# A change to a kernel

A Trainium2 kernel in raw Bass. Each change is traced through the code before it is run; then its result is given, and at the end why.

## The inputs

From the reference program:

~~~python
kernel_name = 'mk_seq_postln_d1_jaxref_r8_4daf74'
~~~

The reference program's inputs, by name, type and shape:

~~~text
L0_attn_x: float32 [16, 256, 128]
L0_attn_w_norm_in: float32 [128]
L0_attn_conv_w: float32 [128, 4]
L0_attn_conv_b: float32 [128]
L0_attn_wq: float32 [128, 512]
L0_attn_wk: float32 [128, 512]
L0_attn_wv: float32 [128, 1024]
L0_attn_w_out: float32 [1024, 128]
L0_attn_w_spike: float32 [128, 512]
L0_attn_w_au: float32 [128, 64]
L0_attn_b_au: float32 [64]
L0_attn_w_ad: float32 [64, 512]
L0_attn_b_ad: float32 [512]
L0_attn_alpha_spike: float32 [1, 8, 64]
L0_attn_w_beta: float32 [128, 8]
L0_attn_b_beta: float32 [8]
L0_attn_beta_spike: float32 [1, 8, 64]
L0_attn_w_hn: float32 [8, 128]
L0_attn_w_u1: float32 [128, 64]
L0_attn_b_u1: float32 [64]
L0_attn_w_u2: float32 [64, 128]
L0_attn_b_u2: float32 [128]
L0_attn_w_ffn: float32 [128]
L0_attn_w_ff1: float32 [128, 512]
L0_attn_w_ff3: float32 [128, 512]
L0_attn_w_ff2: float32 [512, 128]
L0_ffn_centroids: float32 [8, 128]
L0_ffn_ln_g: float32 [8, 128]
L0_ffn_ln_b: float32 [8, 128]
L0_ffn_w1: float32 [8, 512, 128]
L0_ffn_b1: float32 [8, 512]
L0_ffn_w2: float32 [8, 128, 512]
L0_ffn_b2: float32 [8, 128]
~~~

## The kernel

This version passes the check below. Parts that the changes do not touch are left out, as marked.

~~~python
from contextlib import ExitStack
import concourse.bass as bass
from concourse import mybir
F32 = mybir.dt.float32
BF16 = mybir.dt.bfloat16
I32 = mybir.dt.int32
ALU = mybir.AluOpType
ACT = mybir.ActivationFunctionType
AX = mybir.AxisListType
P = 128
NB, NT, D = 16, 256, 128
H, DK, DV = 8, 64, 128
HP = H // 2
CH = 32
NC = NT // CH
TOK = NB * CH
NG = TOK // P
GB = P // CH
UN = HP * NG * 2
R = 64
# ... lines 21 to 29 left out
LMAX = 20.0
# ... lines 31 to 36 stand in the diff
MT = NT32 + E - 1
# ... lines 38 to 46 left out
RW = 2 * D + 2
ZFILL = 16
class Signal:
    def __init__(self, sem, per, start=0):
        self.sem, self.per, self.start = sem, per, start
    def at(self, c, n, back=0):
        return c.loop * self.per + (n + self.start + (c.plus - back) * self.per)
class Bank:
    def __init__(self, tensor, full, drained, fills):
        self.t, self.fills = tensor, list(fills)
        self.full = Signal(full, len(self.fills))
        self.drained = Signal(drained, len(self.fills), 1)
    def filled(self, c, fill, back=0):
        return self.full.at(c, self.fills.index(fill) + 1, back)
    def emptied(self, c, fill, back=0):
        return self.drained.at(c, self.fills.index(fill) + 1, back)
    def freed(self, c, fill):
        return self.drained.at(c, self.fills.index(fill))
    def on(self, tensor):
        other = Bank.__new__(Bank)
        other.t, other.fills, other.full, other.drained = tensor, self.fills, self.full, self.drained
# ... lines 68 to 83 left out
def later(c):
    return looped(c) or c.plus > 0
# ... lines 86 to 88 left out
def build(nc, a, out):
    top = ExitStack()
    with top:
        sem = lambda name: top.enter_context(nc.semaphore(name))
# ... lines 93 to 95 left out
        slot_d = nc.dram_tensor("slot_d", (E * SLOTS, RW), F32, kind="Internal").ap()
        zeroed = sem("slots_zeroed")
        hd = Head(nc, sem, kept, slot_d, zeroed)
# ... lines 99 to 109 left out
        self.ident, self.meanw = sb("ident", [P, P]), sb("meanw", [P, P])
# ... lines 111 to 114 left out
        self.ones, self.before = sb("ones", [P, P], BF16), sb("before", [P, P], BF16)
# ... lines 116 to 118 left out
        self.aff, self.ea, self.ohw = sb("aff", [P, NG, E]), sb("ea", [P, NG, E]), sb("ohw", [P, NG, E])
# ... lines 120 to 122 left out
        self.oh, self.rank = self.oh_t[:, :, :], self.rank_t[:, :]
# ... lines 124 to 127 left out
        sig = lambda name, per, start=0: Signal(sem(name), per, start)
# ... lines 129 to 142 left out
        self.rows, self.ranks = bank("head_rows", ["ff"]), bank("head_ranks", ["rank"])
    def put(self, a, b, rows, ranks, **room):
        other = HeadRoom()
        other.hd, other.a, other.b = self, self.a.on(a), self.b.on(b)
        other.rows, other.ranks = self.rows.on(rows), self.ranks.on(ranks)
        other.x, other.zu, other.tu, other.gate, other.y1 = (room[n] for n in ("x", "zu", "tu", "gate", "y1"))
        other.sq, other.rs, other.h2, other.th = room["sq"], room["rs"], room["h2"], room["th"]
        other.hid, other.xsum, other.xl_t = room["hid"], room["xsum"], room["xl_t"]
        other.xl, other.xh = self.xl, self.xh
        return other
# ... lines 153 to 160 left out
def fill(pe, c, b, name, lhs, rhs, settle, rows=P):
# ... lines 162 to 164 left out
def head_on_tensor(pe, c, w, stage, settle=lambda: None):
    hd = w.hd
# ... lines 167 to 180 left out
        pe.wait_ge(w.rows.drained.sem, w.rows.freed(c, "ff"))
# ... lines 182 to 192 left out
        pe.wait_ge(w.a.drained.sem, w.a.freed(c, "xt"))
# ... lines 194 to 198 left out
        pe.wait_ge(w.a.drained.sem, w.a.emptied(c, "xt"))
        pe.wait_ge(w.b.drained.sem, w.b.freed(c, "aff"))
# ... lines 201 to 206 left out
        pe.wait_ge(w.ranks.drained.sem, w.ranks.freed(c, "rank"))
# ... lines 208 to 214 left out
    hd = w.hd
# ... lines 216 to 240 left out
        act.wait_ge(w.a.full.sem, w.a.filled(c, "xt"))
# ... lines 242 to 245 left out
def head_on_vector(dve, c, w, stage, settle=lambda: None):
    hd = w.hd
# ... lines 248 to 278 left out
        dve.wait_ge(w.rows.full.sem, w.rows.filled(c, "ff"))
# ... lines 280 to 297 left out
        dve.wait_ge(w.rows.drained.sem, w.rows.emptied(c, "ff"))
# ... lines 299 to 306 left out
        dve.wait_ge(w.b.full.sem, w.b.filled(c, "aff"))
        dve.tensor_copy(hd.aff[:, :, :].rearrange("p g e -> p (g e)"), w.b.t[:, 0:NG * E]).then_inc(w.b.drained.sem, 1)
        dve.wait_ge(w.b.drained.sem, w.b.emptied(c, "aff"))
# ... lines 310 to 342 left out
        dve.wait_ge(b.full.sem, b.filled(c, "rank"))
# ... lines 344 to 346 left out
        dve.wait_ge(b.drained.sem, b.emptied(c, "rank"))
# ... lines 348 to 354 left out
def head_on_pool(pool, c, w, stage, settle=lambda: None):
    hd = w.hd
# ... lines 357 to 367 left out
def attention(nc, a, hd, slot_d, zeroed, ctx, sb, sem):
# ... lines 369 to 383 left out
    ident = hd.ident
# ... lines 385 to 393 left out
    xt, xsq = sb("xt", [P, TOK]), sb("xsq", [P, TOK])
# ... lines 395 to 403 left out
    yt = sb("yt", [P, 8, P])
    kq = sb("kq", [P, 2, 2, TOK])
# ... lines 406 to 414 left out
    tu = kq[:, 0, :, :].rearrange("p m (i j) -> p (m i) j", j=CH)
    stat = sb("stat", [P, UN * 4 + UN])
    logit, beta = sb("logit", [P, UN]), sb("beta", [P, UN])
    act_n, nrm, inv = sb("act_n", [P, UN]), sb("nrm", [P, 2, UN]), sb("inv", [P, 2, UN])
    sqn = sb("sqn", [P, 2, UN])
    cvec, q2 = sb("cvec", [P, UN]), sb("q2", [P, UN])
# ... lines 421 to 426 stand in the diff
    sums = kqsq[0][0:16, :]
    unit_rows = [t[:, 2 * j:2 * j + 2, :].rearrange("p h v -> p (h v)") for t in (nv, ysq) for j in range(2)]
    yss, yr = sb("yss", [P, H]), sb("yr", [P, H])
    attn = hd.attn
    psum = [ctx.enter_context(nc.psum_tensor(f"ps{i}", [P, 512], F32)) for i in range(8)]
    def bank(i, name, fills):
        return Bank(psum[i], sem(f"{name}_full"), sem(f"{name}_drained"), fills)
    front = ["ms", "au", "sd0", "sd1", "sd2", "sd3"] + [f"{n}{p}" for p in range(HP) for n in ("ab", "cnt")] + ["beta"]
# ... lines 435 to 449 stand in the diff
    bv = bank(5, "value", values_turned)
    bd = [bank(6 + j, f"delta{j}", of_pairs(("leaf", "cross")[j]) + of_tiles("d")[:-1]) for j in range(2)]
# ... lines 452 to 458 stand in the diff
    bank_of = {f: b for b in front_banks + main_banks for f in b.fills if f[0] != "d" and f != "last"}
    sig = lambda name, per: Signal(sem(name), per)
# ... lines 461 to 474 left out
    l_ready, g_ready, hv_ready = sig("l_ready", 1), sig("g_ready", 1), sig("hv_ready", 1)
# ... lines 476 to 485 left out
    a_stored, na_loaded = sig("a_stored", 16), sig("na_loaded", 64)
    tu_cleared, tri_step, tri_done = sig("tu_cleared", 1), sem("tri_step"), sig("tri_done", 1)
    u_stored = sig("u_stored", 16)
# ... lines 489 to 495 stand in the diff
    loads = [
        (wau[:, :], a["w_au"]), (wsd[:, :], a["w_spike"]), (bau[:, :], a["b_au"].unsqueeze(1)),
# ... lines 498 to 518 left out
    def iterations(eng, first, body, finish=lambda c: None, late=lambda: None):
        first(Chunk(0))
        late()
        body(Chunk(0), Chunk(0, 1), None)
        for n in range(1, NC - 1):
            body(Chunk(0, n), Chunk(0, n + 1), Chunk(0, n - 1))
        body(Chunk(0, NC - 1), None, Chunk(0, NC - 2))
        finish(Chunk(0, NC - 1))
# ... lines 527 to 540 left out
        def settle(c):
            if looped(c):
                sp_e.sem_inc(passed_sp, 1)
# ... lines 544 to 580 left out
    def _(pool):
# ... lines 582 to 604 left out
        def settle(c):
            if looped(c):
                pool.sem_inc(passed_pool, 1)
# ... lines 608 to 612 left out
        def differences(c, p):
            g3 = mem[:, p, :, :].rearrange("p b t -> p (b t)")
            for dst, span, anchor in ((dleaf, LEAF, LEAF // 2 - 1), (dpair, BLK, LEAF - 1),
                                      (dblk, CH, BLK - 1), (dend, CH, CH - 1)):
                v = g3.rearrange("p (n t) -> p n t", t=span)
                i = pool.tensor_tensor(dst[:, p % 2, :].rearrange("p (n t) -> p n t", t=span), v,
# ... lines 619 to 629 stand in the diff
            pool.wait_ge(h_ready.sem, h_ready.at(c, 1))
            settle(now)
            pool.tensor_copy(hv[:, :], h[:, :]).then_inc(hv_ready.sem, 1)
# ... lines 633 to 638 stand in the diff
                differences(c, p)
            pool.wait_ge(kend_ready.sem, kend_ready.at(c, HP))
            settle(c)
            pool.memset(tu, 0.0).then_inc(tu_cleared.sem, 1)
            if before(last):
                pool.wait_ge(hd.scattered.sem, hd.scattered.at(before(last), 16 * NG))
            if last:
# ... lines 646 to 653 stand in the diff
                pool.wait_ge(zeroed, 16 * ZFILL)
                head_on_pool(pool, last, room, "scatter", lambda: settle(c))
# ... lines 656 to 660 left out
        pool.tensor_tensor(wout[:, :, :], wout[:, :, :], w_hn[:, :].unsqueeze(2).broadcast_to([P, H, D]),
                           ALU.mult).then_inc(s_wout, 1)
        pool.tensor_scalar(hd.bu1[:, :], hd.bu1[:, :], 0.5, None, ALU.mult).then_inc(s_wout, 1)
# ... lines 664 to 672 stand in the diff
        def square_x(f):
            if later(f):
                act.wait_ge(hn_ready.sem, hn_ready.at(f, 1, 1))
            act.wait_ge(x_loaded.sem, x_loaded.at(f, 16))
            act.activation(xsq[:, :], xt[:, :], ACT.Square).then_inc(xsq_ready.sem, 1)
# ... lines 678 to 700 left out
        def decays(f, step):
            if step < 3:
                for p in ((0,), (1, 2), (3,))[step]:
                    x = mem[:, p, :, :].rearrange("p b t -> p (b t)")
                    act.wait_ge(xa_ready.sem, xa_ready.at(f, p + 1))
                    act.activation(x, x, ACT.Exp, scale=-1.0).then_inc(e1_ready.sem, 1)
            if step == 5:
                b = bank_of[f"cnt{HP - 1}"]
                act.wait_ge(b.drained.sem, b.emptied(f, f"cnt{HP - 1}"))
                x = mem[:, :, :, :].rearrange("p a b t -> p (a b t)")
                act.activation(x, x, ACT.Ln, bias=1.0).then_inc(l_ready.sem, 1)
                act.wait_ge(beta_step.sem, beta_step.at(f, 3))
                act.activation(beta[:, :], logit[:, :], ACT.Exp, scale=-1.0).then_inc(beta_step.sem, 1)
        def keys(c, p):
            s = p % 2
            if p >= 2 or later(c):
                act.wait_ge(kend_ready.sem, kend_ready.at(c, p - 1))
            if p == 0 and later(c):
                act.wait_ge(u_stored.sem, u_stored.at(c, 16, 1))
            for j, name in ((0, "k"), (1, "q")):
                b = bank_of[f"{name}{p}"]
                act.wait_ge(b.full.sem, b.filled(c, f"{name}{p}"))
                act.activation(kq[:, s, j, :], b.t[:, :], ACT.Copy).then_inc(kq_ready.sem, 1)
        def squares(c, p):
            for j, name in ((0, "k"), (1, "q")):
                b = bank_of[f"{name}{p}"]
                if p:
                    act.wait_ge(kqsq_used.sem, kqsq_used.at(c, 2 * p + j - 1))
# ... lines 729 to 740 stand in the diff
            if g == 0 and last:
                act.wait_ge(hd.gated.sem, hd.gated.at(last, 1))
# ... lines 743 to 748 stand in the diff
        def factors(c, p, parts=(0, 1)):
# ... lines 750 to 763 left out
        def ends_turned(c, p):
# ... lines 765 to 768 left out
                    act.wait_ge(lb.full.sem, lb.filled(c, "last", 1))
            act.activation(kend_t[:, :, p, :], b.t[:, :].rearrange("p (g k) -> p g k", g=NG),
                           ACT.Copy).then_inc(b.drained.sem, 1)
        def body(c, nxt, last):
            keys(c, 1)
# ... lines 774 to 793 stand in the diff
                           bias=tiny_t[:, 0:1]).then_inc(bn.drained.sem, 1)
            act.wait_ge(bn.drained.sem, bn.emptied(c, "ss"))
            act.sem_inc(norm_step.sem, 1)
# ... lines 797 to 807 left out
            if last:
# ... lines 809 to 814 left out
                for stage in ("rstd0", "xt", "rstd1"):
                    head_on_scalar(act, last, room, stage)
# ... lines 817 to 861 stand in the diff
# ... lines 862 to 864 left out
            act.activation(sumblk[:, :], sumblk_f, ACT.Copy).then_inc(s_zero, 1)
# ... lines 866 to 882 left out
    def _(pe):
        def settle(c):
            if looped(c):
                pe.sem_inc(passed_pe, 1)
# ... lines 887 to 932 left out
        def keys(c, p, now=None):
            for name, wt in (("k", wk), ("q", wq)):
                b = bank_of[f"{name}{p}"]
                pe.wait_ge(b.drained.sem, b.freed(c, f"{name}{p}"))
                settle(now if now else c)
                pe.matmul(b.t[:, :], wt[:, P * p:P * p + P], h[:, :], start=True, stop=True).then_inc(b.full.sem, 1)
# ... lines 939 to 999 left out
                pe.wait_ge(bv.drained.sem, bv.emptied(c, "last", 1))
# ... lines 1001 to 1019 left out
        def read_state(c, i, runs):
            g, h2 = i // 2, i % 2
            rows = slice(DK * h2, DK * h2 + DK)
            pe.wait_ge(by.drained.sem, by.freed(c, f"y{i}"))
            settle(c)
            for hp in range(HP):
                for b4 in range(GB):
                    b = GB * g + b4
                    m = pe.matmul(by.t[CH * b4:CH * b4 + CH, DV * hp:DV * hp + DV],
                                  kq_start[rows, hp, 1, CH * b:CH * b + CH], state[rows, hp, b, :],
                                  start=(hp == 0), stop=False)
            m.then_inc(row_step, runs.next())
            return runs.n
        def read_chunk(c, i, state_read):
            g, h2 = i // 2, i % 2
            pe.wait_ge(bw.drained.sem, bw.emptied(c, f"w{i}"))
            pe.wait_ge(row_step, state_read)
            settle(c)
            for hp in range(HP):
                for b4 in range(GB):
                    part = slice(CH * b4, CH * b4 + CH)
                    m = pe.matmul(by.t[part, DV * hp:DV * hp + DV], ab[part, hp, 1, 2 * g + h2, :], w[part, i % 3, hp, :],
                                  start=False, stop=(hp == HP - 1))
            m.then_inc(by.full.sem, 1)
        def delta(c, n, phase, runs, first_half=0):
# ... lines 1045 to 1053 left out
            for j in range(2):
                for x in range(2):
                    for h2 in range(2):
                        b4 = 2 * j + (h2 + phase) % 2
                        part, hp = slice(CH * b4, CH * b4 + CH), 2 * q + x
# ... lines 1059 to 1067 left out
        def values(c, i):
            g, q = i // 2, i % 2
            if i == 0:
                pe.wait_ge(hv_ready.sem, hv_ready.at(c, 1))
            pe.wait_ge(bv.drained.sem, bv.freed(c, f"v{i}"))
# ... lines 1073 to 1087 stand in the diff
                pe.wait_ge(b.drained.sem, b.emptied(c, f"t{2 * g + q}"))
            b = bank_of[f"o{g}"]
            pe.wait_ge(b.drained.sem, b.freed(c, f"o{g}"))
            settle(c)
            for hh in range(H):
                m = pe.matmul(b.t[:, 0:P], wout[:, head_at(hh), :], yt[:, hh, :], start=(hh == 0), stop=(hh == H - 1))
            m.then_inc(b.full.sem, 1)
# ... lines 1095 to 1102 left out
        def body(c, nxt, last):
            runs = Count()
            squares(c, 0)
# ... lines 1106 to 1123 stand in the diff
                if nxt and p == 1:
                    mean_square(nxt)
            values(c, 0)
            if nxt:
                pe.wait_ge(bn.drained.sem, bn.emptied(c, "ss"))
                tokens(nxt, 0)
            for j in range(2):
                pe.wait_ge(bd[j].drained.sem, bd[j].freed(c, "d0"))
            if last:
                head_on_tensor(pe, last, room, "u1", lambda: settle(c))
# ... lines 1134 to 1192 stand in the diff
            pe.wait_ge(s_basic, 4)
# ... lines 1194 to 1200 left out
        def late():
            pe.wait_ge(s_cleared, 2)
            pe.wait_ge(s_late, n_late)
# ... lines 1204 to 1211 stand in the diff
        def settle(c):
            if looped(c):
                dve.sem_inc(passed_dve, 1)
# ... lines 1215 to 1333 left out
        def cross_products(c, p):
            s = p % 2
            both = lambda t: t.unsqueeze(1).broadcast_to([P, 2, TOK])
            if p:
                b = bank_of[f"cross{p - 1}"]
                dve.wait_ge(b.full.sem, b.filled(c, f"cross{p - 1}"))
            elif later(c):
                dve.wait_ge(a_stored.sem, a_stored.at(c, 16, 1))
            dve.wait_ge(e_ready.sem, e_ready.at(c, p + 1))
            dve.tensor_tensor(kq_pair[:, :, :], kq[:, s, :, :], both(dpair[:, s, :]), ALU.mult)
            dve.tensor_tensor(kq_blk[:, :, :], kq[:, s, :, :], both(dblk[:, s, :]), ALU.mult).then_inc(
                cross_ready.sem, 1)
# ... lines 1346 to 1354 left out
                    dve.wait_ge(lb.drained.sem, lb.emptied(c, "last", 1))
# ... lines 1356 to 1366 left out
        def mask_cross(c, p):
# ... lines 1368 to 1378 left out
            dve.scalar_tensor_tensor(
                out=abp[:, :, BLK:CH], in0=b.t[:, 256:512].rearrange("p (x i) -> p x i", i=BLK),
                scalar=rowmask[:, 2:3], in1=abp[:, :, BLK:CH], op0=ALU.mult, op1=ALU.add).then_inc(b.drained.sem, 1)
        by2 = lambda t: t[:, :].rearrange("p (h a) -> p h a", h=2)
        of_group = lambda t, g: t.rearrange("p (a g h) -> p g h a", g=NG, h=2)[:, g, :, :]
# ... lines 1384 to 1395 stand in the diff
            a3 = ab[:, p, 0, :, :]
            dve.tensor_tensor(a3, a3, eye[:, :].unsqueeze(1).broadcast_to([P, 8, CH]), ALU.add).then_inc(ab_ready.sem, 1)
            dve.wait_ge(ab_ready.sem, ab_ready.at(c, p + 1))
            if p == 2 and later(c):
                dve.wait_ge(ysum_step.sem, ysum_step.at(c, TILES, 1))
# ... lines 1401 to 1406 stand in the diff
            dve.wait_ge(norm_step.sem, norm_step.at(c, 4))
            dve.tensor_tensor(sqn[:, :, :], inv[:, :, :], inv[:, :, :], ALU.mult).then_inc(norm_step.sem, 1)
            dve.wait_ge(norm_step.sem, norm_step.at(c, 5))
            dve.tensor_tensor(cvec[:, :], beta[:, :], sqn[:, 0, :], ALU.mult).then_inc(norm_step.sem, 1)
            dve.tensor_scalar(q2[:, :], sqn[:, 1, :], 1.0 / DV, None, ALU.mult).then_inc(norm_step.sem, 1)
# ... lines 1412 to 1417 stand in the diff
                              cvec[:, 8 * p:8 * p + 8].rearrange("p (g h) -> p g h", h=2).unsqueeze(3)
                              .broadcast_to([P, NG, 2, CH]), ALU.mult).then_inc(ca_ready.sem, 1)
        def solve(c, nxt, last):
            stages = {0: "y1", 5: "h2", 8: 0, 11: 1, 15: 2, 19: 3, 25: "stat0", 27: "xl", 28: "stat1", 30: "xh"}
            rest = [n for n in range(2 * CH)] if nxt else []
            dve.sem_inc(pace.sem, 2)
            if last:
# ... lines 1425 to 1427 left out
                head_on_vector(dve, last, room, "zu")
            if nxt:
# ... lines 1430 to 1435 stand in the diff
            dve.tensor_copy(diag(tu), diag(na)).then_inc(tri_step, 1)
            if nxt:
                driven(nxt)
            for j in range(CH - 1):
# ... lines 1440 to 1452 left out
                if j % 4 == 0:
                    dve.sem_inc(pace.sem, 1)
# ... lines 1455 to 1458 left out
            dve.wait_ge(tri_step, 2 * CH - 2)
# ... lines 1460 to 1474 stand in the diff
                dve.wait_ge(banks[j].full.sem, banks[j].filled(c, name))
                for x in range(4):
                    hp, b = 2 * (n % 2) + x % 2, GB * (n // 2) + 2 * j + x // 2
                    k = dve.scalar_tensor_tensor(
                        out=state[:, hp, b, :], in0=state[:, hp, b, :], scalar=gam[:, hp, b:b + 1],
                        in1=banks[j].t[:, DV * x:DV * x + DV], op0=ALU.mult, op1=ALU.add)
                k.then_inc(banks[j].drained.sem, 1)
        routing = {1: "pick", 2: "sums", 3: "gates", 6: "slots"}
        def body(c, nxt, last):
            if not later(c):
# ... lines 1485 to 1492 stand in the diff
                mask_leaves(c, p)
                if p + 1 < HP:
                    cross_products(c, p + 1)
# ... lines 1496 to 1507 left out
                    scaled_rows(c, p)
# ... lines 1509 to 1552 stand in the diff
            dve.memset(bsel[:, :, :], 0.0).then_inc(bsel_cleared, 1)
            dve.tensor_scalar(bau[:, :], bau[:, :], 0.5, None, ALU.mult).then_inc(s_zero, 1)
            dve.wait_ge(bsel_cleared, 1)
            halves = ((slice(0, DK), 0), (slice(DK, P), 4))
# ... lines 1557 to 1568 left out
        def first(c):
# ... lines 1570 to 1581 left out
            for n in range(2 * CH):
# ... lines 1583 to 1589 stand in the diff
    wall = sb("wall", [P, E, EW])
# ... lines 1591 to 1595 left out
    gate, sq, y1, h2, rs, xsum, xl_t = (sb(n, [P, TOK]) for n in ("gate", "sq", "y1", "h2", "rs", "xsum", "xl_t"))
# ... lines 1597 to 1608 left out
    psum = [ctx.enter_context(nc.psum_tensor(f"pf{i}", [P, 512], F32)) for i in range(8)]
    room = hd.put(psum[0], psum[1], psum[2], psum[3], x=x0[:, :], zu=hz[:, :], tu=ht[:, :], gate=gate[:, :], y1=y1[:, :],
# ... lines 1611 to 1641 left out
        rows = slot_d.rearrange("(n p) d -> n p d", p=P)
# ... lines 1643 to 1777 left out
        step = Count()
# ... lines 1779 to 1913 left out
~~~

## The check

Each version is built for the chip and then run in the instruction-level simulator with its race detector on. The run must end, and the outputs must be finite and agree with the reference within bounds. A version can fail by a data race, a semaphore race, a deadlock, NaN or inf, wrong values, a read of memory that it has not written, or a refusal by the build. The simulator fills memory that was never written with NaN and refuses most reads of bytes that still belong to an earlier tile.

## Change 1, to the kernel above

~~~diff
--- before.py
+++ after.py
@@ -31,6 +31,8 @@
 TILES = 2 * NG
 EXP_LOG_SET = 6
 STEPS = HP + 3
+EARLY = 3
+TURNS, PROJECTIONS = {3: 0, 5: 1}, {4: 0, 6: 1}
 PACES = 2 + CH // 4
 KEEP_WARM = 2
 NT32 = NB * NT // P
@@ -421,6 +423,7 @@
     state = sb("state", [P, HP, NB, DV])
     ub = sb("ub", [P, 2, 8, P])
     nv, r, w = sb("nv", [P, HP, DV]), sb("r", [P, HP, DV]), sb("w", [P, 3, HP, DV])
+    right = (r, nv)
     tmp, sumblk_f = nv[:, 0:2, :].rearrange("p h v -> p (h v)"), nv[:, 3, :]
     ysb, ysq = sb("ysb", [P, 2, 8, DV]), sb("ysq", [P, 4, DV])
     kqsq = [t.rearrange("p h v -> p (h v)") for t in (r[:, :, :], w[:, 2, :, :])]
@@ -435,15 +438,15 @@
     front_banks = [bank(0, "front0", front[0::2] + ["k0"]), bank(1, "front1", front[1::2] + ["q0"])]
     of_pairs = lambda name: [f"{name}{p}" for p in range(HP)]
     of_tiles = lambda name: [f"{name}{i}" for i in range(TILES)]
-    predictions, values_turned, reads = of_tiles("p") + ["last", f"o{NG - 1}"], ["v0"], []
+    predictions, values_turned, reads = of_tiles("p") + ["last"], ["v0"], of_tiles("y")
     for i in range(TILES):
-        reads.append(f"y{i}")
         if i + 1 < TILES:
             values_turned.append(f"v{i + 1}")
-        if i % 2 == 0 and i:
-            values_turned.append(f"t{i - 2}")
-            reads += [f"t{i - 1}", f"o{i // 2 - 1}"]
-    values_turned += ["last", f"t{TILES - 2}", f"t{TILES - 1}"]
+        if i in TURNS:
+            values_turned += [f"t{2 * TURNS[i]}", f"t{2 * TURNS[i] + 1}"]
+        if i in PROJECTIONS:
+            values_turned.append(f"o{PROJECTIONS[i]}")
+    values_turned += ["last", "t4", "t5", "o2", "t6", "t7", "o3"]
     bp = bank(2, "pred", of_pairs("kend") + predictions)
     bw = bank(3, "write", of_pairs("q")[1:] + of_tiles("w"))
     by = bank(4, "read", of_pairs("k")[1:] + reads)
@@ -452,7 +455,7 @@
     last_bd = (bp, bv)
     main_banks = [bp, bw, by, bv] + bd
     bn = bank(1, "norm", ["sq", "ss"])
-    room = hd.put(bd[0].t, bd[1].t, by.t, front_banks[1].t, x=xsq[:, :], zu=kq[0:R, 1, 0, :], tu=kq[0:R, 1, 1, :],
+    room = hd.put(bd[0].t, bd[1].t, front_banks[0].t, front_banks[1].t, x=xsq[:, :], zu=kq[0:R, 1, 0, :], tu=kq[0:R, 1, 1, :],
                   gate=dend[:, 0, :], y1=dend[:, 1, :], sq=dleaf[:, 0, :], rs=dleaf[:, 1, :], h2=eleaf[:, 0, :],
                   th=[dpair[:, j, :] for j in range(2)],
                   hid=[dblk[:, 0, :], dblk[:, 1, :], km[:, :], kend[:, :]], xsum=eleaf[:, 1, :], xl_t=kq[:, 1, 1, :])
@@ -489,7 +492,7 @@
     ub_loaded = [sig(f"ub_loaded{j}", 128) for j in range(2)]
     yss_ready, ylog, yrs_ready = sig("yss_ready", NG), sig("ylog", NG), sig("yrs_ready", NG)
     ysum_step, yn_ready = sig("ysum_step", TILES), sig("yn_ready", NG)
-    yr_ready = sig("yr_ready", NG)
+    yr_ready, ysq_ready = sig("yr_ready", NG), sig("ysq_ready", TILES)
     ones_made = sem("ones_made")
     conv_loads = [(wnorm[:, :], a["w_norm_in"].unsqueeze(1)), (convw[:, :], a["conv_w"]),
                   (convb[:, :], a["conv_b"].unsqueeze(1))]
@@ -619,11 +622,20 @@
                                        v[:, :, anchor:anchor + 1].broadcast_to([P, TOK // span, span]),
                                        ALU.subtract)
             i.then_inc(d_ready.sem, 1)
-        def early_differences(c, now):
-            pool.wait_ge(g_ready.sem, g_ready.at(c, 1))
+        def early_differences(c, p, now):
+            if p == 0:
+                pool.wait_ge(g_ready.sem, g_ready.at(c, 1))
             settle(now)
-            differences(c, 0)
-            differences(c, 1)
+            differences(c, p)
+        def scale_read(c, g, now):
+            pool.wait_ge(yrs_ready.sem, yrs_ready.at(c, g + 1))
+            settle(now)
+            by2 = yr[:, :].rearrange("p (h a) -> p h a", h=2)
+            pool.tensor_tensor(by2, by2, inv[:, 1, :].rearrange("p (a g h) -> p g h a", g=NG, h=2)[:, g, :, :],
+                               ALU.mult).then_inc(yr_ready.sem, 1)
+            pool.wait_ge(yr_ready.sem, yr_ready.at(c, g + 1))
+            pool.tensor_tensor(ysb[:, g % 2, :, :], ysb[:, g % 2, :, :],
+                               yr[:, :].unsqueeze(2).broadcast_to([P, H, DV]), ALU.mult).then_inc(yn_ready.sem, 1)
         def keep_h(c, now):
             if later(c):
                 pool.wait_ge(bv.full.sem, bv.filled(c, f"v{TILES - 1}", 1))
@@ -633,6 +645,8 @@
         def body(c, nxt, last):
             if nxt:
                 load_x(nxt)
+            if last:
+                scale_read(last, NG - 1, c)
             for p in range(2, HP):
                 pool.wait_ge(kend_ready.sem, kend_ready.at(c, p - 1))
                 settle(c)
@@ -646,8 +660,13 @@
                 head_on_pool(pool, last, room, "xsum", lambda: settle(c))
             if last:
                 pool.wait_ge(hd.xsum_ready.sem, hd.xsum_ready.at(last, 1))
+            scale_read(c, 0, c)
+            scale_read(c, 1, c)
             if nxt:
-                early_differences(nxt, c)
+                early_differences(nxt, 0, c)
+            scale_read(c, 2, c)
+            if nxt:
+                early_differences(nxt, 1, c)
                 pool.wait_ge(d_ready.sem, d_ready.at(nxt, 2))
                 keep_h(nxt, c)
             if last:
@@ -664,9 +683,10 @@
         pool.tensor_scalar(hd.wf2[:, :, :], hd.wf2[:, :, :], 0.5, None, ALU.mult).then_inc(s_wout, 1)
         pool.tensor_scalar(hd.bu2[:, :], hd.bu2[:, :], 0.5, None, ALU.mult).then_inc(s_wout, 1)
         def first(c):
-            early_differences(c, c)
+            early_differences(c, 0, c)
+            early_differences(c, 1, c)
             keep_h(c, c)
-        iterations(pool, first, body)
+        iterations(pool, first, body, lambda c: scale_read(c, NG - 1, c))
     @block.scalar
     def _(act):
         load_exp_log_table(nc, act)
@@ -729,12 +749,11 @@
                 elif later(c):
                     act.wait_ge(bd[j].full.sem, bd[j].filled(c, f"d{TILES - 2}", 1))
                 act.activation(kqsq[j], b.t[:, :], ACT.Square).then_inc(b.drained.sem, 1)
-        def turned(c, g):
-            for q in range(2):
-                b = bank_of[f"t{2 * g + q}"]
-                act.wait_ge(b.full.sem, b.filled(c, f"t{2 * g + q}"))
-                act.activation(yt[:, 4 * q:4 * q + 4, :].rearrange("p h t -> p (h t)"), b.t[:, :],
-                               ACT.Copy).then_inc(b.drained.sem, 1)
+        def turned(c, g, q):
+            b = bank_of[f"t{2 * g + q}"]
+            act.wait_ge(b.full.sem, b.filled(c, f"t{2 * g + q}"))
+            act.activation(yt[:, 4 * q:4 * q + 4, :].rearrange("p h t -> p (h t)"), b.t[:, :],
+                           ACT.Copy).then_inc(b.drained.sem, 1)
         def projected(c, g, last=None):
             b = bank_of[f"o{g}"]
             act.wait_ge(b.full.sem, b.filled(c, f"o{g}"))
@@ -743,6 +762,8 @@
             act.activation(attn[:, P * g:P * g + P], b.t[:, 0:P], ACT.Copy).then_inc(b.drained.sem, 1)
         def read_rstd(c, g):
             act.wait_ge(yss_ready.sem, yss_ready.at(c, g + 1))
+            if g or later(c):
+                act.wait_ge(yn_ready.sem, yn_ready.at(c, g) if g else yn_ready.at(c, NG, 1))
             act.activation(yr[:, :], yss[:, :], ACT.Ln, bias=eps_t[:, 0:1]).then_inc(ylog.sem, 1)
             act.wait_ge(ylog.sem, ylog.at(c, g + 1))
             act.activation(yr[:, :], yr[:, :], ACT.Exp, scale=-0.5).then_inc(yrs_ready.sem, 1)
@@ -774,20 +795,27 @@
             if last:
                 read_rstd(last, NG - 1)
             factors(c, 1)
+            if last:
+                turned(last, NG - 2, 0)
             squares(c, 1)
-            if last:
-                turned(last, NG - 1)
-                projected(last, NG - 1)
             for p in range(2, HP):
                 factors(c, p)
                 ends_turned(c, p - 2)
                 if nxt:
                     (square_x, rsqrt_x)[p - 2](nxt)
+                if last:
+                    turned(last, NG - 4 + p, 3 - p)
                 keys(c, p)
                 squares(c, p)
+                if last and p == 2:
+                    projected(last, NG - 2)
+            if last:
+                turned(last, NG - 1, 1)
             ends_turned(c, HP - 2)
             act.wait_ge(bn.full.sem, bn.filled(c, "sq"))
             act.activation(sums, bn.t[0:16, :], ACT.Copy).then_inc(bn.drained.sem, 1)
+            if last:
+                projected(last, NG - 1)
             act.wait_ge(bn.full.sem, bn.filled(c, "ss"))
             act.activation(sqn[:, :, :].rearrange("p m (a g h) -> p (m a) g h", g=NG, h=2),
                            bn.t[:, 0:2 * UN].rearrange("p (g a h) -> p a g h", g=NG, h=2), ACT.Ln,
@@ -817,45 +845,52 @@
             elif nxt:
                 load_exp_log_table(nc, act)
             if nxt:
-                decays(nxt, 0)
-            for i in range(TILES + 1):
+                for step in range(EARLY):
+                    decays(nxt, step)
+            for i in range(TILES):
                 if last and i == 1:
                     head_on_scalar(act, last, room, "ea")
                 if nxt and i == TILES - 1:
                     keys(nxt, 0)
-                if i < TILES:
-                    act.wait_ge(bw.full.sem, bw.filled(c, f"w{i}"))
-                    if i >= 3:
-                        spent = i - 2 if i % 2 else i - 3
-                        for j in range(2):
-                            act.wait_ge(bd[j].full.sem, bd[j].filled(c, f"d{spent}"))
-                    act.activation(w[:, i % 3, :, :].rearrange("p h v -> p (h v)"), bw.t[:, :],
-                                   ACT.Copy).then_inc(bw.drained.sem, 1)
+                act.wait_ge(bw.full.sem, bw.filled(c, f"w{i}"))
+                if nxt and i >= 3:
+                    spent = i - 2 if i % 2 else i - 3
+                    for j in range(2):
+                        act.wait_ge(bd[j].full.sem, bd[j].filled(c, f"d{spent}"))
+                elif i >= 3:
+                    act.wait_ge(by.drained.sem, by.emptied(c, f"y{i - 2}"))
+                act.activation(w[:, i % 3, :, :].rearrange("p h v -> p (h v)"), bw.t[:, :],
+                               ACT.Copy).then_inc(bw.drained.sem, 1)
                 if nxt and i == TILES - 1:
-                    factors(nxt, 0, (0,))
-                if i % 2 and 2 < i < TILES:
-                    projected(c, i // 2 - 1, last)
-                if nxt and i == TILES - 1:
-                    factors(nxt, 0, (1,))
-                if i % 2 == 0 and 0 < i < TILES:
+                    factors(nxt, 0)
+                if i in TURNS:
+                    turned(c, TURNS[i], 0)
+                if i in PROJECTIONS:
+                    projected(c, PROJECTIONS[i], last)
+                g, q = i // 2, i % 2
+                act.wait_ge(by.full.sem, by.filled(c, f"y{i}"))
+                ytile = ysb[:, g % 2, 4 * q:4 * q + 4, :]
+                act.activation(ytile, by.t[:, :].rearrange("p (h v) -> p h v", v=DV),
+                               ACT.Copy).then_inc(by.drained.sem, 1)
+                if i in TURNS:
+                    turned(c, TURNS[i], 1)
+                act.wait_ge(by.drained.sem, by.emptied(c, f"y{i}"))
+                if i:
+                    act.wait_ge(ysum_step.sem, ysum_step.at(c, i))
+                act.activation(ysq[:, :, :], ytile, ACT.Square).then_inc(ysq_ready.sem, 1)
+                if i % 2 == 0 and i:
                     read_rstd(c, i // 2 - 1)
-                if i < TILES:
-                    g, q = i // 2, i % 2
-                    act.wait_ge(by.full.sem, by.filled(c, f"y{i}"))
-                    if i:
-                        act.wait_ge(ysum_step.sem, ysum_step.at(c, i))
-                    ytile = by.t[:, :].rearrange("p (h v) -> p h v", v=DV)
-                    act.activation(ysb[:, g % 2, 4 * q:4 * q + 4, :], ytile, ACT.Copy)
-                    act.activation(ysq[:, :, :], ytile, ACT.Square).then_inc(by.drained.sem, 1)
-                if nxt and i + 1 < STEPS:
-                    decays(nxt, i + 1)
-                if i % 2 == 0 and 0 < i < TILES:
-                    turned(c, i // 2 - 1)
+                if nxt and i + EARLY < STEPS:
+                    decays(nxt, i + EARLY)
             if nxt:
                 squares(nxt, 0)
         def finish(c):
+            for q in range(2):
+                turned(c, NG - 2, q)
+            projected(c, NG - 2)
             read_rstd(c, NG - 1)
-            turned(c, NG - 1)
+            for q in range(2):
+                turned(c, NG - 1, q)
             projected(c, NG - 1)
         def first(c):
             square_x(c)
@@ -1073,15 +1108,14 @@
             settle(c)
             pe.matmul(bv.t[:, :], hv[:, P * g:P * g + P], wv[:, 512 * q:512 * q + 512],
                       start=True, stop=True).then_inc(bv.full.sem, 1)
-        def turn(c, g):
+        def turn(c, g, q):
             pe.wait_ge(yn_ready.sem, yn_ready.at(c, g + 1))
-            for q in range(2):
-                b = bank_of[f"t{2 * g + q}"]
-                pe.wait_ge(b.drained.sem, b.freed(c, f"t{2 * g + q}"))
-                settle(c)
-                for hq in range(4):
-                    m = pe.transpose(b.t[:, P * hq:P * hq + P], ysb[:, g % 2, 4 * q + hq, :], ident[:, :])
-                m.then_inc(b.full.sem, 1)
+            b = bank_of[f"t{2 * g + q}"]
+            pe.wait_ge(b.drained.sem, b.freed(c, f"t{2 * g + q}"))
+            settle(c)
+            for hq in range(4):
+                m = pe.transpose(b.t[:, P * hq:P * hq + P], ysb[:, g % 2, 4 * q + hq, :], ident[:, :])
+            m.then_inc(b.full.sem, 1)
         def project(c, g):
             for q in range(2):
                 b = bank_of[f"t{2 * g + q}"]
@@ -1106,18 +1140,25 @@
             keys(c, 1)
             leaves(c, 0, runs)
             crosses(c, 0, runs)
+            if last:
+                turn(last, NG - 2, 0)
             squares(c, 1)
-            if last:
-                turn(last, NG - 1)
-                project(last, NG - 1)
             turn_ends(c, 0)
             for p in range(1, HP):
                 leaves(c, p, runs)
                 if p == HP - 1:
+                    if last:
+                        project(last, NG - 1)
                     squares_turned(c)
                 if p + 1 < HP:
+                    if last:
+                        turn(last, NG - 3 + p, 2 - p)
                     keys(c, p + 1)
                 crosses(c, p, runs)
+                if last and p == 1:
+                    project(last, NG - 2)
+                if last and p == 2:
+                    turn(last, NG - 1, 1)
                 if p + 1 < HP:
                     squares(c, p + 1)
                 turn_ends(c, p)
@@ -1134,59 +1175,68 @@
             if nxt:
                 tokens(nxt, 1)
             predict(c, 0)
-            pe.wait_ge(by.drained.sem, by.freed(c, "y0"))
             pe.wait_ge(bw.drained.sem, bw.freed(c, "w0"))
             stages = {0: "u2", 2: "ms", 3: 0, 4: 1, 5: 2, 6: 3, 7: "ff", 8: "xt", 9: "aff"}
             for n in range(PACES):
                 pe.wait_ge(pace.sem, pace.at(c, n + 1))
                 settle(c)
                 if last and n in stages:
+                    if stages[n] == "ff":
+                        pe.wait_ge(front_banks[0].drained.sem,
+                                   front_banks[0].emptied(nxt, "sd2") if nxt else front_banks[0].emptied(c, "k0"))
                     head_on_tensor(pe, last, room, stages[n], lambda: settle(c))
                 for k in range(KEEP_WARM):
                     pe.matmul(bw.t[:, :], ident[:, :], wv[:, 0:512], start=True, stop=True)
             if nxt:
+                if last:
+                    pe.wait_ge(hd.rows.drained.sem, hd.rows.emptied(last, "ff"))
                 decays(nxt, 0)
-            for i in range(TILES + 1):
+            predict(c, 1)
+            state_read = read_state(c, 0, runs)
+            values(c, 1)
+            if nxt:
+                for step in range(1, EARLY):
+                    decays(nxt, step)
+            for i in range(TILES):
                 g, h2 = i // 2, i % 2
-                if i < TILES:
+                if nxt and i == TILES - 1:
+                    if last:
+                        pe.wait_ge(hd.ranks.drained.sem, hd.ranks.emptied(last, "rank"))
+                    keys(nxt, 0, c)
+                if last and i == 5:
+                    f = nxt if nxt else c
+                    pe.wait_ge(front_banks[1].drained.sem, front_banks[1].emptied(f, f"cnt{HP - 1}"))
+                    head_on_tensor(pe, last, room, "rank", lambda: settle(c))
+                pe.wait_ge(bp.drained.sem, bp.emptied(c, f"p{i}"))
+                if h2 == 0:
+                    pe.wait_ge(ub_loaded[g % 2].sem, ub_loaded[g % 2].at(c, 64 * (g // 2) + 64))
+                pe.wait_ge(bw.drained.sem, bw.freed(c, f"w{i}"))
+                settle(c)
+                for hp in range(HP):
+                    m = pe.matmul(bw.t[:, DV * hp:DV * hp + DV], ub[:, g % 2, 2 * hp + h2, :], right[h2][:, hp, :],
+                                  start=True, stop=True)
+                m.then_inc(bw.full.sem, 1)
+                if nxt and i + EARLY < STEPS:
+                    decays(nxt, i + EARLY)
+                if i:
                     if i + 1 < TILES:
                         values(c, i + 1)
-                    if nxt and i + 1 < STEPS:
-                        decays(nxt, i + 1)
-                    if nxt and i == TILES - 1:
-                        if last:
-                            pe.wait_ge(hd.ranks.drained.sem, hd.ranks.emptied(last, "rank"))
-                        keys(nxt, 0, c)
-                    if last and i == 5:
-                        f = nxt if nxt else c
-                        pe.wait_ge(front_banks[1].drained.sem, front_banks[1].emptied(f, f"cnt{HP - 1}"))
-                        head_on_tensor(pe, last, room, "rank", lambda: settle(c))
-                    pe.wait_ge(bp.drained.sem, bp.emptied(c, f"p{i}"))
-                    if h2 == 0:
-                        pe.wait_ge(ub_loaded[g % 2].sem, ub_loaded[g % 2].at(c, 64 * (g // 2) + 64))
-                    pe.wait_ge(bw.drained.sem, bw.freed(c, f"w{i}"))
-                    settle(c)
-                    for hp in range(HP):
-                        m = pe.matmul(bw.t[:, DV * hp:DV * hp + DV], ub[:, g % 2, 2 * hp + h2, :], r[:, hp, :],
-                                      start=True, stop=True)
-                    m.then_inc(bw.full.sem, 1)
-                    if h2 and g:
-                        project(c, g - 1)
-                    if i + 1 < TILES:
                         predict(c, i + 1)
-                    if last and i == 0:
-                        pe.wait_ge(hd.rows.drained.sem, hd.rows.emptied(last, "ff"))
                     state_read = read_state(c, i, runs)
-                    if last and i == 1:
-                        pe.wait_ge(hd.a.drained.sem, hd.a.emptied(last, "xt"))
-                        pe.wait_ge(hd.b.drained.sem, hd.b.emptied(last, "aff"))
-                    deltas = ([i - 1] if i else []) + ([i] if i == TILES - 1 else [])
-                    halves = [delta(c, n, 0, runs) for n in deltas]
-                    read_chunk(c, i, state_read)
-                    for n, half in zip(deltas, halves):
-                        delta(c, n, 1, runs, half)
-                if i % 2 == 0 and 0 < i < TILES:
-                    turn(c, i // 2 - 1)
+                if i in TURNS:
+                    turn(c, TURNS[i], 0)
+                if i in PROJECTIONS:
+                    project(c, PROJECTIONS[i])
+                if last and i == 1:
+                    pe.wait_ge(hd.a.drained.sem, hd.a.emptied(last, "xt"))
+                    pe.wait_ge(hd.b.drained.sem, hd.b.emptied(last, "aff"))
+                deltas = ([i - 1] if i else []) + ([i] if i == TILES - 1 else [])
+                halves = [delta(c, n, 0, runs) for n in deltas if nxt]
+                read_chunk(c, i, state_read)
+                for n, half in zip(deltas, halves):
+                    delta(c, n, 1, runs, half)
+                if i in TURNS:
+                    turn(c, TURNS[i], 1)
             pe.wait_ge(row_step, runs.n)
             pe.sem_clear(row_step)
         def first(c):
@@ -1204,8 +1254,10 @@
             pe.wait_ge(s_wout, 4)
             keys(Chunk(0), 0)
         def finish(c):
-            turn(c, NG - 1)
-            project(c, NG - 1)
+            for g in (NG - 2, NG - 1):
+                for q in range(2):
+                    turn(c, g, q)
+                project(c, g)
         iterations(pe, first, body, finish, late)
     @block.vector
     def _(dve):
@@ -1384,12 +1436,6 @@
         def sum_read(c, g):
             dve.wait_ge(ysum_step.sem, ysum_step.at(c, 2 * g + 2))
             dve.tensor_tensor(by2(yss), by2(yss), of_group(q2[:, :], g), ALU.mult).then_inc(yss_ready.sem, 1)
-        def scale_read(c, g):
-            dve.wait_ge(yrs_ready.sem, yrs_ready.at(c, g + 1))
-            dve.tensor_tensor(by2(yr), by2(yr), of_group(inv[:, 1, :], g), ALU.mult).then_inc(yr_ready.sem, 1)
-            dve.wait_ge(yr_ready.sem, yr_ready.at(c, g + 1))
-            dve.tensor_tensor(ysb[:, g % 2, :, :], ysb[:, g % 2, :, :],
-                              yr[:, :].unsqueeze(2).broadcast_to([P, H, DV]), ALU.mult).then_inc(yn_ready.sem, 1)
         def unit_rows_of(c, p):
             b = bank_of[f"cross{p}"]
             dve.wait_ge(b.drained.sem, b.emptied(c, f"cross{p}"))
@@ -1401,6 +1447,8 @@
             dve.transpose(unit_rows[p], a3.rearrange("p u i -> p (u i)")).then_inc(turn_ready.sem, 1)
         def norms(c):
             dve.wait_ge(norm_step.sem, norm_step.at(c, 2))
+            if later(c):
+                dve.wait_ge(yn_ready.sem, yn_ready.at(c, NG, 1))
             dve.tensor_scalar(nrm[:, :, :], sqn[:, :, :], EPS, None, ALU.add).then_inc(norm_step.sem, 1)
             dve.wait_ge(norm_step.sem, norm_step.at(c, 3))
             dve.reciprocal(inv[:, :, :], nrm[:, :, :]).then_inc(norm_step.sem, 1)
@@ -1412,6 +1460,8 @@
             dve.wait_ge(norm_step.sem, norm_step.at(c, 7))
         def scaled_rows(c, p):
             dve.wait_ge(turn_ready.sem, turn_ready.at(c, p + 1))
+            if p == 0 and later(c):
+                dve.wait_ge(bv.full.sem, bv.filled(c, f"o{NG - 1}", 1))
             ca4 = ca.rearrange("p (g u j) -> p g u j", g=NG, u=H)
             dve.tensor_tensor(ca4[:, :, 2 * p:2 * p + 2, :],
                               unit_rows[p].rearrange("p (g h j) -> p g h j", g=NG, h=2),
@@ -1430,6 +1480,8 @@
                 silu_low_rank(nxt)
             if last:
                 head_on_vector(dve, last, room, "u1")
+            values(c, 0)
+            residual(c, 0)
             dve.wait_ge(na_loaded.sem, na_loaded.at(c, 64))
             dve.wait_ge(tu_cleared.sem, tu_cleared.at(c, 1))
             diag = lambda t: t.rearrange("p i j -> p (i j)")[:, 0:CH * CH:CH + 1]
@@ -1460,15 +1512,24 @@
             dve.sem_clear(tri_step)
         def values(c, i):
             dve.wait_ge(bv.full.sem, bv.filled(c, f"v{i}"))
-            if i == 0:
+            if i == 1:
                 dve.wait_ge(tri_done.sem, tri_done.at(c, 1))
-            if i:
-                dve.wait_ge(bp.drained.sem, bp.emptied(c, f"p{i - 1}"))
-            elif later(c):
-                dve.wait_ge(bp.drained.sem, bp.emptied(c, f"p{TILES - 1}", 1))
-            dve.tensor_tensor(nv[:, :, :], bv.t[:, :].rearrange("p (a v) -> p a v", v=DV),
+            if i >= 2:
+                dve.wait_ge(bw.full.sem, bw.filled(c, f"w{i - 2}"))
+            dve.tensor_tensor(right[i % 2][:, :, :], bv.t[:, :].rearrange("p (a v) -> p a v", v=DV),
                               of_tile(nrm[:, 0, :], i).unsqueeze(2).broadcast_to([P, HP, DV]),
                               ALU.mult).then_inc(bv.drained.sem, 1)
+        def residual(c, i):
+            dve.wait_ge(bv.drained.sem, bv.emptied(c, f"v{i}"))
+            dve.wait_ge(bp.full.sem, bp.filled(c, f"p{i}"))
+            dve.tensor_tensor(right[i % 2][:, :, :], right[i % 2][:, :, :], bp.t[:, :].rearrange("p (h v) -> p h v", v=DV),
+                              ALU.subtract).then_inc(bp.drained.sem, 1)
+        def sum_squares(c, n):
+            dve.wait_ge(ysq_ready.sem, ysq_ready.at(c, n + 1))
+            if n % 2 == 0 and (n or later(c)):
+                dve.wait_ge(ylog.sem, ylog.at(c, n // 2) if n else ylog.at(c, NG, 1))
+            dve.tensor_reduce(yss[:, 4 * (n % 2):4 * (n % 2) + 4], ysq[:, :, :], AX.X,
+                              ALU.add).then_inc(ysum_step.sem, 1)
         def add_delta(c, n):
             banks, name = (last_bd, "last") if n == TILES - 1 else (bd, f"d{n}")
             for j in range(2):
@@ -1485,8 +1546,6 @@
                 leaf_products(c, 0)
                 cross_products(c, 0)
             end_products(c, 0)
-            if last:
-                scale_read(last, NG - 1)
             for p in range(HP):
                 if p + 1 < HP:
                     leaf_products(c, p + 1)
@@ -1509,44 +1568,36 @@
             if nxt:
                 low_rank(nxt)
             solve(c, nxt, last)
-            values(c, 0)
             if last:
                 head_on_vector(dve, last, room, "aff")
             if nxt:
                 decays(nxt, 0)
-            for i in range(TILES + 1):
-                g, q = i // 2, i % 2
-                if i < TILES:
-                    if i:
-                        dve.wait_ge(bw.full.sem, bw.filled(c, f"w{i - 1}"))
-                    elif later(c):
-                        dve.wait_ge(bw.full.sem, bw.filled(c, f"w{TILES - 1}", 1))
-                    dve.wait_ge(bv.drained.sem, bv.emptied(c, f"v{i}"))
-                    dve.wait_ge(bp.full.sem, bp.filled(c, f"p{i}"))
-                    dve.tensor_tensor(r[:, :, :], nv[:, :, :], bp.t[:, :].rearrange("p (h v) -> p h v", v=DV),
-                                      ALU.subtract).then_inc(bp.drained.sem, 1)
-                    if i + 1 < TILES:
-                        values(c, i + 1)
-                if nxt and i == TILES:
-                    leaf_products(nxt, 0)
-                    cross_products(nxt, 0)
-                if i >= 2:
+            values(c, 1)
+            residual(c, 1)
+            if nxt:
+                for step in range(1, EARLY):
+                    decays(nxt, step)
+            for i in range(TILES):
+                if nxt and i >= 2:
                     add_delta(c, i - 2)
-                if i == TILES:
-                    add_delta(c, TILES - 1)
+                if i and i + 1 < TILES:
+                    values(c, i + 1)
+                    residual(c, i + 1)
                 if i:
-                    n = i - 1
-                    dve.wait_ge(by.drained.sem, by.emptied(c, f"y{n}"))
-                    dve.tensor_reduce(yss[:, 4 * (n % 2):4 * (n % 2) + 4], ysq[:, :, :], AX.X,
-                                      ALU.add).then_inc(ysum_step.sem, 1)
-                if i and q == 0:
-                    sum_read(c, g - 1)
-                    if i < TILES:
-                        scale_read(c, g - 1)
+                    sum_squares(c, i - 1)
+                if i and i % 2 == 0:
+                    sum_read(c, i // 2 - 1)
                 if last and i in routing:
                     head_on_vector(dve, last, room, routing[i])
-                if nxt and i + 1 < STEPS:
-                    decays(nxt, i + 1)
+                if nxt and i + EARLY < STEPS:
+                    decays(nxt, i + EARLY)
+            if nxt:
+                leaf_products(nxt, 0)
+                cross_products(nxt, 0)
+                add_delta(c, TILES - 2)
+                add_delta(c, TILES - 1)
+            sum_squares(c, TILES - 1)
+            sum_read(c, NG - 1)
         def make_constants():
             dve.wait_ge(s_const, n_const)
             dve.memset(au[R:R + 1, :], 1.0).then_inc(s_zero, 1)
@@ -1583,7 +1634,7 @@
                 membrane(n)
             for step in range(STEPS):
                 decays(c, step)
-        iterations(dve, first, body, lambda c: scale_read(c, NG - 1))
+        iterations(dve, first, body)
 def feed_forward(nc, a, hd, slot_d, zeroed, out, ctx, sb, sem):
     made_d = nc.dram_tensor("made_d", (NTOK + E * SLOTS, D), F32, kind="Internal").ap()
     ident, ones = hd.ident, hd.ones
~~~

### Trace

Step 1. Inventory.
- Constants: EARLY=3, TURNS {3:0,5:1}, PROJECTIONS {4:0,6:1}. With the unchanged sizes NC=8, NG=4, HP=4, TILES=8, STEPS=7.
- `right = (r, nv)`: the right-hand side alternates between two SBUF tensors.
- Fill lists: `reads` is y0..y7 only (bank 4), o3 leaves bank 2, and every t and o fill is in bank 5 (`bv`).
- `room`: head rows move from `by.t` to front bank 0.
- New signal `ysq_ready`, 8 per chunk.
- Pool: `scale_read` arrives from Vector; early differences are split; a finish is added.
- Scalar: `turned` per half, a `yn_ready` wait in `read_rstd`, copies and squares of y in separate steps, new placement of turned/projected, new finish.
- Tensor: `turn` per half, new body order, `halves` gains `if nxt`, finish covers groups 2 and 3.
- Vector: `values`/`residual` split, `sum_squares`, `add_delta` only under `nxt`, waits in `norms` and `scaled_rows`, finish removed.

Step 2. Fill list of `bv`, built by hand. i=0..2 append v1, v2, v3. i=3 appends v4, t0, t1. i=4: v5, o0. i=5: v6, t2, t3. i=6: v7, o1. Then last, t4, t5, o2, t6, t7, o3. Indices: v0..v4 0-4, t0 5, t1 6, v5 7, o0 8, v6 9, t2 10, t3 11, v7 12, o1 13, last 14, t4 15, t5 16, o2 17, t6 18, t7 19, o3 20. Per chunk 21.

Step 3. Does Tensor fill in that order in a middle chunk? v0 and v1 come before the loop; i=1, 2, 3 give v2, v3, v4; i=3 then gives t0 before `read_chunk` and t1 after it. i=4: v5, o0. i=5: v6, t2, t3. i=6: v7, o1. i=7: deltas [6, 7], the second going to `last_bd = (bp, bv)`. The next body gives `turn(last, 2, 0)`=t4; p=1: `turn(last, NG - 3 + p, 2 - p)`=t5, then o2; p=2: t6, then t7; p=3: o3. The order agrees with the list, and `values(c, 0)` follows.

Step 4. Does Scalar drain in the same order? Body: t4 after `factors(c, 1)`; p=2: `turned(last, 2, 1)`=t5, then o2; p=3: t6; then t7 and, after `sums`, o3. `yt` half 0 is rewritten by t6 only after `projected(last, NG - 2)` waited for o2 full, so the projection has read it. In the main loop o0 at i=4 precedes t2 at i=5. Agreed.

Step 5. `ysb` slots. Group 2 overwrites slot 0 at i=4. Scalar waited for t0 and t1 full at i=3, so both transposes had finished. Group 3 at i=6 follows t2/t3 at i=5. The next chunk's group 0 follows t4/t5 in the body. Closed by the waits inside `turned`.

Step 6. `r` and `nv` as right-hand sides. Tile 0 writes `r`, which also holds `sums`; `values(c, 0)` sits in `solve`, after `norms` consumed "ss", whose matmul read `sums`. Tile 1 writes `nv` after `tri_done`. Tile i>=2 waits `bw.filled(c, f"w{i - 2}")`, the matmul that read the same tensor. Tile 7 reads `nv`; the next chunk's `unit_rows` writes into `nv` follow `sum_squares(c, 7)`, whose `ysq_ready` follows y7, issued after w7. MATMULs complete in program order by the Trainium skill's TensorE page, so this is ordered.

Step 7. `w` has three slots. In chunks with `nxt`, Scalar at i=3 waits for d1, i=4 for d1, i=5 for d3: each is the second delta of tile i-3's group, and both deltas of a group read its two tiles. In the final chunk it waits y{i-2} emptied, later than `read_chunk(i-3)`. That branch already assumes that the final chunk has no deltas.

Step 8. `yr`, `yss`, `inv`. `read_rstd` waits `yn_ready` for the previous group before rewriting `yr`. `sum_squares` at even n waits `ylog` before rewriting `yss`. `norms` waits `yn_ready.at(c, NG, 1)` before rewriting `inv`, now read by Pool. Pool's operands are all SBUF, legal for that engine.

Step 9. Head rows in front bank 0: "ff" waits for sd2 emptied of `nxt` or for k0 of `c`; `decays(nxt, 0)` waits `hd.rows.emptied(last, "ff")`. Both sides are guarded on Tensor, the engine that fills the bank.

Step 10. The last trip. `iterations` calls `body(Chunk(0, NC - 1), None, Chunk(0, NC - 2))`, so `nxt` is None. Tensor has
`halves = [delta(c, n, 0, runs) for n in deltas if nxt]`: an empty list at every i. `for n, half in zip(deltas, halves)` then makes no trip. So neither phase of delta 7 is issued, and fill "last" never increments `bv.full`. Vector has `if nxt:` around `add_delta(c, TILES - 1)`, so nothing increments `bv.drained` for it either.

Step 11. Does finish tolerate the missing fill? Tensor's finish opens with `turn(c, 2, 0)`: `pe.wait_ge(b.drained.sem, b.freed(c, f"t{2 * g + q}"))`. `bank_of["t4"]` is `bv`. `freed` = `drained.at(c, 15)` = 15 + start 1 + 7*21 = 163. Increments available: the initial 1 implied by `start=1`, 7*21=147 for chunks 0..6, and in chunk 7 fills v0..o1, which are 14. Sum 162. The 163rd would be the drain of "last".

Step 12. Can anything else supply it? Scalar's finish first waits `b.filled(c, "t4")` = 16 + 147 = 163 on `bv.full`; Tensor has made 147 + 14 = 161. Scalar drains nothing before that wait is met. Vector's finish is gone and its body ends at `sum_read(c, NG - 1)`. Pool only scales `ysb`. Neither finish contains a substitute `sem_inc`. The inside of `delta` is left out, but it is not called. A left-out unconditional increment would already have been surplus in the passing kernel, where `delta` and `add_delta` drained "last" in every chunk. The `bd` and `bp` fills skipped in this chunk have no later attention fill behind them; only `bv` has t4..o3 behind the hole.

Step 13. Might an earlier cycle exist? `predict(c, 1)` needs `residual(c, 0)`, which Vector runs inside `solve` before the triangular steps; its inputs v0 and p0 are issued before the pace loop. Pool's `scale_read(c, 0)` needs `yrs_ready` from Scalar at i=2, and t0 waits for it only at i=3. `early_differences(nxt, 0)` needs the decays of step 6, issued at i=3; `factors(nxt, 0)` is at i=7. No cycle appears there.

Step 14. Weighing. Buffer reuse and the ordinary chunks close on printed waits. Chunk 7 skips "last", yet `freed(c, "t4")` still counts it: 162 against 163, on every schedule. The forecast is that Tensor blocks at the first turn of finish, with Scalar blocked on `bv.full` beside it. A race in the rearranged middle chunks, in lines left out, is the remaining alternative.

Verdict before the run: it deadlocks (chance of passing: 4 in 100).

### Result

The version deadlocked.

~~~text
DeadlockException: Deadlock detected!
simulate(): machine quiescent with 18 timeline(s) still parked — deadlock:
  Core 0: PE waits for ACT, ACT waits for PE.
  Core 0: PE is stuck at I-13876 (Matmult, kernel.py:1117): value_drained (Sem142) is 162 and must be >= 163. ACT I-3017 (Activation, kernel.py:755) would add 1, but 
~~~

## Trying a fix

Steps 10 to 12 of the trace found this fault: the final chunk skips the fill "last" of `bv`. In the message PE's wait reads `value_drained` 162 against 163, and ACT's adding instruction is parked behind its own wait for t4; the message is cut there.

~~~diff
--- before.py
+++ after.py
@@ -1255,4 +1255,7 @@
             keys(Chunk(0), 0)
         def finish(c):
+            pe.wait_ge(bv.drained.sem, bv.freed(c, "last"))
+            pe.sem_inc(bv.full.sem, 1)
+            pe.sem_inc(bv.drained.sem, 1)
             for g in (NG - 2, NG - 1):
                 for q in range(2):
~~~

The wait for 162 is met once o1 is drained. The two increments then supply the missing counts: drained reaches 163, and t4 lifts full from 162 to 163. Both come after every increment that the earlier waits count, so no earlier wait is met too soon. The counts for t5 to o3 follow. The remaining risk is a wait on a skipped `bd` or `bp` fill in left-out lines, or a later fault in the finish that the deadlock hid. Chance of passing: 86 in 100.

The patched version passed the check.

The run confirms that the three lines on Tensor cure the fault and that no second one was hidden behind it in the check; it was not run on a chip. Nothing of the change is given up. The added wait for o1's drain asks for nothing that t4's wait for 163 does not need too. That ACT's own wait is the one for t4 is read from the code: the printed part of the message says only that ACT waits for PE. No second place to mend shows: the skipped `bp` and `bd` fills have no later attention fill in their lists.

## Why change 1 failed

The rule is from the code: `Bank` counts by position in the list, so a fill that is skipped must still be counted in both `full` and `drained` when a later fill stands behind it. Before the change every chunk issued and drained "last", the final one included, so the counts held.

A chip would hang too (not run): the Trainium skill's page on debugging hangs lists unsatisfiable semaphore waits as a cause.

The trace in hindsight. The forecast was right. Steps 10 to 12 decided it, and they hold. Step 12 also reasons about an increment in the left-out part of `delta`; the printed 162 settles that none came on `drained`. Step 13's "needs the decays of step 6" rests on left-out lines for `g_ready`. Its doubt about an earlier cycle, and step 14's about a race in the middle chunks, are settled for the check by the patched version, which differs only by one wait and two increments in Tensor's finish. That says nothing of a chip.

To carry over. When a change skips a fill, in any trip, of a bank whose waits count by position in a list, recount both the full and the drained semaphore for every later fill of that bank, in the same trip, in later trips and in the finish code.
